# A change to a kernel

A Trainium2 kernel in Tile for eight cores. Each change is traced through the code before it is run; then its result is given, and at the end why.

## The inputs

From the reference program:

~~~python
kernel_name = 'mk_early_fusion_d1_tok_img768_r4_0e612b'
~~~

The reference program's inputs, by name, type and shape, before any split over the cores:

~~~text
x: bfloat16 [32, 3, 224, 224]
txt: bfloat16 [32, 77, 192]
L0_tok_W: bfloat16 [192, 3, 16, 16]
L0_tok_b: bfloat16 [192]
L0_attn_dw_w: bfloat16 [192, 1, 9]
L0_attn_pw_w: bfloat16 [12, 16, 16]
L0_attn_pw_b: bfloat16 [192]
L0_attn_ak_w: bfloat16 [12, 9, 16]
L0_attn_ak_b: bfloat16 [108]
L0_attn_pt_w: bfloat16 [192, 192]
L0_attn_pt_b: bfloat16 [192]
L0_ffn_Wg: bfloat16 [192, 8]
L0_ffn_W1: bfloat16 [8, 192, 1024]
L0_ffn_W2: bfloat16 [8, 512, 192]
~~~

## The kernel

This version passes the check below. Parts that the changes do not touch are left out, as marked.

~~~python
import numpy as np
import ml_dtypes
import concourse.bass as bass
import concourse.tile as tile
from concourse import mybir
from concourse.libnrt import PhysicalAddress
from concourse.replica_groups import get_dma_mask_from_physical
from concourse.libnrt import logical_to_physical_core_id
BF = mybir.dt.bfloat16
F32 = mybir.dt.float32
U32 = mybir.dt.uint32
I32 = mybir.dt.int32
ALU = mybir.AluOpType
ACTF = mybir.ActivationFunctionType
AX = mybir.AxisListType
NB = 4
L = 333
D = 192
T = 111
NT = 3
H = 12
KK = 9
IPG = 16
E = 8
HF = 512
CAP = int(1.2 * 32 * L / E)
REG = 768
CH = 256
RW = 196
BIG = 1 << 20
W = 400
def input_shard_spec():
    c = ("core_a", "core_b", "hbm")
    return {"x": (c, None, None, None), "txt": (c, None, None)}
def _hilbert(p):
    n = 1 << p
    pts = np.zeros((n * n, 2), dtype=np.int32)
    for d in range(n * n):
# ... lines 39 to 51 left out
        pts[d] = (x, y)
    return pts
def _consts():
    c = {}
# ... lines 56 to 85 left out
    c["mk"] = mk
    val = np.zeros((128, 256), np.float32)
    val[0, 0:T] = 1
    val[0, 128:256] = 1
    c["val"] = val
    io = np.tile(np.arange(8, dtype=np.float32), (128, 1))
    z = np.zeros((128, 3 * 384), np.float32)
    z[0:98] = c["pm"]
    a = np.concatenate([si, mk, io], axis=1)
    b2 = np.concatenate([z, ut, val], axis=1)
    return (np.ascontiguousarray(a).astype(ml_dtypes.bfloat16),
            np.ascontiguousarray(b2).astype(ml_dtypes.bfloat16))
BIAS = [0.02 * i for i in range(40)]
class Plan:
    HOP = 0.15
    def __init__(self, slots):
        self.free = {}
        self.slots = {k: [0.0] * n for k, n in slots.items()}
        self.done = {}
        self.live = []
        self.table = "exp"
        self.banks = list(range(slots["mm"]))
        self.cur = None
        self.fill = None
    def take(self):
        k = self.banks.pop(0)
        self.cur["banks"].append(k)
        return k
    def start(self, it):
        op = it["next"]
        if op[0] == "wait":
            if any(k not in self.done for k in op[1]):
                return None
            return max([it["t"]] + [self.done[k] for k in op[1]])
        if op[0] == "acq":
            h = sorted(self.slots[op[1]])
            return None if len(h) < op[2] else max(it["t"], h[op[2] - 1])
        if op[0] == "lat":
            return it["t"]
        return max(it["t"] + self.HOP, self.free.get(op[0], 0.0))
    def step(self, it):
        t = self.start(it)
# ... lines 128 to 130 left out
        elif op[0] == "lat":
            t += op[1]
        elif op[0] != "wait":
            if op[0] == "PE" and self.fill:
                self.fill(t - self.free["PE"])
            t += op[1]
            if len(op) > 2 and op[2] != self.table:
                t += 1.3
                self.table = op[2]
# ... lines 140 to 142 left out
    def pull(self, it):
        self.cur = it
        while True:
            op = it["next"] = next(it["g"], None)
            if op is not None and op[0] == "rel":
                if op[1] == "mm":
                    self.banks += it["banks"]
                    it["banks"] = []
                self.slots[op[1]] += [it["t"]] * op[2]
            elif op is not None and op[0] == "done":
                self.done[op[1]] = it["t"] + (op[2] if len(op) > 2 else 0.0)
            else:
                return
    def add(self, *gens):
        for pr, g in gens:
            it = {"g": g, "t": 0.0, "pr": pr, "banks": []}
            self.pull(it)
            self.live.append(it)
    def run(self, until=lambda: False):
        while not until():
            self.live = [it for it in self.live if it["next"] is not None]
            if not self.live:
                return
            c = [(self.start(it), i) for i, it in enumerate(self.live)]
            i = min((t + self.live[i]["pr"], i) for t, i in c if t is not None)[1]
            self.step(self.live[i])
def kernel(tc: tile.TileContext, ins: dict, outs: list) -> None:
# ... lines 170 to 172 left out
    V, A, G, P, S = nc.vector, nc.scalar, nc.gpsimd, nc.tensor, nc.sync
# ... lines 174 to 186 left out
    er = np.tile(np.arange(8, dtype=np.float32) * REG, (128, 1))
# ... lines 188 to 192 left out
    xd = [nc.dram_tensor(f"xd{q}", [E * REG, RW], BF) for q in range(2)]
    yd = [nc.dram_tensor(f"yd{q}", [2 * L * 2, 192], BF) for q in range(2)]
    import contextlib
    with contextlib.ExitStack() as es:
# ... lines 197 to 200 left out
        fk = es.enter_context(tc.sbuf_pool(name="ffn", bufs=3))
        f6 = es.enter_context(tc.sbuf_pool(name="ffn6", bufs=6))
        f4 = es.enter_context(tc.sbuf_pool(name="ffn4", bufs=4))
# ... lines 204 to 207 left out
        def ct(name, shape, dt=BF):
            return cp.tile(shape, dt, name=name)
        big = ct("big", [128, 8 * NB * NT * 192])
        RV = big[:].rearrange("p (r f) -> p r f", r=8)
        X = [big[:, b * 3136:(b + 1) * 3136].rearrange("p (h w) -> p h w", h=14) for b in range(NB)]
        Wn = big[:, 12544:14080].rearrange("p (c f) -> p c f", c=2)
        Wp = big[:, 14080:15616].rearrange("p (c j o) -> p c j o", c=2, j=8)
        WT = big[0:96, 16128:18176].rearrange("p (j o) -> p j o", j=8)
# ... lines 216 to 219 left out
        ident = si[:, 8:136]
# ... lines 221 to 223 left out
        def load_x(b, sh, eng):
            for c in range(3):
                eng.dma_start(X[b][48 * sh + c * 16:48 * sh + c * 16 + 16, :, 0:224 - 8 * sh],
                              xin[b, c].rearrange("(ph py) w -> py ph w", py=16)[:, :, 8 * sh:224])
        def shift_x(b):
            flat = big[:, b * 3136:(b + 1) * 3136]
            S.dma_start(flat[48:96, 0:3128], flat[0:48, 8:3136])
# ... lines 231 to 263 left out
        akn = ct("akn", [108, 16])
        G.dma_start(akn[:], ins["L0_attn_ak_w"].rearrange("h k i -> (h k) i"))
        ptn = ct("ptn", [128, 2, 192])
        A.dma_start(ptn[:, 0, :], ins["L0_attn_pt_w"][0:128])
        A.dma_start(ptn[0:64, 1, :], ins["L0_attn_pt_w"][128:192])
        with nc.allow_non_contiguous_dma(reason="small"):
            G.dma_start(pwb[:, 0:1], pb[0:128])
# ... lines 271 to 273 left out
        akbr = ct("akbr", [1, 108])
        G.dma_start(akbr[:], ins["L0_attn_ak_b"].rearrange("(o a) -> o a", o=1))
        ptbr = ct("ptbr", [1, 192])
        G.dma_start(ptbr[:], ins["L0_attn_pt_b"].rearrange("(o a) -> o a", o=1))
        tkt = ct("tkt", [128, 2, NT, 2], I32)
        S.dma_start(tkt[:], dr_tk.rearrange("p (a t k) -> p a t k", a=2, t=NT))
# ... lines 280 to 282 left out
        rmask = ct("rmask", [1, 128], F32)
        S.dma_start(rmask[:], dr_mask[bass.ds(pid, 1), :])
        WG = ct("WG", [128, 2, 8])
        G.memset(WG[0:64, 1, :], 0.0)
        S.dma_start(WG[:, 0, :], ins["L0_ffn_Wg"][0:128])
        S.dma_start(WG[64:128, 1, :], ins["L0_ffn_Wg"][128:192])
        HB = [ct(f"HB{b}", [128, NT, 192]) for b in range(NB)]
        XT0 = [ct(f"XT0_{b}", [128, W]) for b in range(NB)]
        XT1 = [ct(f"XT1_{q}", [128, W]) for q in range(NB // 2)]
        XN = [ct(f"XN{b}", [128, 640]) for b in range(NB)]
        H2 = HB
        XK = [ct(f"XK{b}", [128, NT, 2, RW]) for b in range(NB)]
# ... lines 295 to 302 left out
            V.memset(XK[b][:, :, :, 194:196], 0.0)
            G.tensor_copy(XK[b][:, :, :, 192:194].bitcast(I32), tkt[:, b % 2].unsqueeze(3))
        OSB = ct("OSB", [128, NB, NT, 192])
        mh = ct("mh", [128, NT], F32)
        V.memset(mh[:], -0.5)
        TT = NB * NT
        OH = ct("OH", [128, TT, 16])
        WW = ct("WW", [128, TT, 2], F32)
        PS = ct("PS", [128, TT, 16], F32)
        DS = ct("DS", [128, TT, 2], U32)
        MM = [pmm.tile([128, 512], F32, name=f"mm{i}") for i in range(4)]
        turn = [0, 0]
        plan = Plan({"mm": 4, "tp": 2, "ff": 2, "img": 3, "exp": 6, "xg": 4, "act": 4, "xs": 8, "pr": 4})
        for m in MM:
            V.memset(m[:], 0.0)
        def warm(us):
            if us > 0.4 and plan.banks:
                for _ in range(int(0.6 * us / 0.067)):
                    P.matmul(MM[plan.banks[0]][:, 0:128], lhsT=zz[:], rhs=zz[:], start=True, stop=True)
        plan.fill = warm
        def bank():
            return MM[plan.take()][:]
        def bank2():
            return bank().rearrange("p (a f) -> p a f", a=2)
        SL = [ct(f"SL{i}", [128, 2, 256]) for i in range(3)]
        for t_ in SL:
            G.memset(t_[:], 0.0)
        CW = ct("CW", [128, 9, 2, 128])
        AK = ct("AK", [128, 3, 108])
        AKB = ct("AKB", [128, 108])
        PTW = ct("PTW", [128, 3, 192])
        PTB = ct("PTB", [128, 192])
# ... lines 335 to 342 left out
        CA = {}
# ... lines 344 to 347 left out
        ET = mybir.EngineType
        with tc.manual_schedule(engines={ET.PE, ET.DVE}):
            for s in range(2):
                V.tensor_copy(Wp[:, :, :, 48 * s:48 * s + 48],
                              Wn.rearrange("p c (r s j) -> p c s j r", s=2, j=8)[:, :, s])
            for _ in range(44):
                P.matmul(MM[0][:, 0:128], lhsT=zz[:], rhs=zz[:], start=True, stop=True)
            for c in range(2):
                for h in range(2):
                    tp = ptp.tile([128, 1024], BF, name="tp")
                    for i in range(4):
                        P.transpose(tp[0:96, i * 128:(i + 1) * 128], Wp[:, c, 4 * h + i, :], ident)
                    V.tensor_copy(WT[:, 4 * h:4 * h + 4, c * 128:(c + 1) * 128], tp[0:96, 0:512].rearrange("p (j o) -> p j o", j=4))
            V.tensor_copy(tokbf[:], tokb[:])
        W1 = ct("W1", [128, E, 1024])
        W1c = ct("W1c", [128, E, 512])
        W2 = ct("W2", [128, E, 4, 192])
        for e in range(E):
            S.dma_start(W1[:, e, :], ins["L0_ffn_W1"][e, 0:128, :])
            S.dma_start(W1c[0:64, e, :], ins["L0_ffn_W1"][e, 128:192, 512:1024])
            S.dma_start(W1c[64:128, e, :], ins["L0_ffn_W1"][e, 128:192, 0:512])
            S.dma_start(W2[:, e, :, :], ins["L0_ffn_W2"][e].rearrange("(j p) d -> p j d", p=128))
        xz = ct("xz", [128, 3, RW])
        G.memset(xz[:], 0.0)
        G.memset(xz[:, :, 192:194].bitcast(I32), BIG)
        for q in range(2):
            S.dma_start(xd[q][:, :].rearrange("(p i r) w -> p i (r w)", i=16, r=3),
                        xz[:].rearrange("p r w -> p (r w)").unsqueeze(1).to_broadcast([128, 16, 3 * RW]))
        def layernorm(src, out_, nm):
            yield "DVE", 1.23
            st = sk.tile([128, NT, 6], F32, name="st" + nm)
            mv = sk.tile([128, NT, 2], F32, name="mv" + nm)
            for t in range(NT):
# ... lines 381 to 383 left out
            rs = sk.tile([128, NT], F32, name="rs" + nm)
            rv = sk.tile([128, NT], F32, name="rv" + nm)
# ... lines 386 to 389 left out
            nb = sk.tile([128, NT], F32, name="nb" + nm)
            V.scalar_tensor_tensor(nb[:], mv[:, :, 0], -1.0, rs[:], ALU.mult, ALU.mult)
            yield "ACT", 1.3
            for t in range(NT):
                A.activation(out_(t), src[:, t, :], ACTF.Identity, bias=nb[:, t:t + 1], scale=rs[:, t:t + 1])
        def three():
            x0, x1 = bank2(), bank2()
            r = [x0[:, 0, 0:192], x0[:, 1, 0:192], x1[:, 0, 0:192]]
            return tuple(r) + (x0[:, :, 0:192],)
        def evac3(dst, src):
            A.copy(dst[:, 0:2], src[3])
            A.copy(dst[:, 2], src[2])
        def front(b):
            yT = wk.tile([128, 2, 196], BF, name="yT")
            yield "wait", [f"x{b}"]
            yield "acq", "ff", 1
            yield "PE", 1.75
            yps = pff.tile([128, 512], F32, name="ff")
            xv = X[b][0:96].rearrange("p h (w j) -> p j h w", j=16)
# ... lines 409 to 413 left out
            for c in range(2):
                A.activation(yT[:, c, :], yps[:, c * 196:(c + 1) * 196], ACTF.Identity, bias=tokbf[:, c:c + 1])
            yield "rel", "ff", 1
            yield "acq", "tp", 1
            yield "PE", 0.35
            tp = ptp.tile([128, 1024], BF, name="tp")
            tpv = tp[0:98, 0:384].rearrange("p (a d) -> p a d", a=2)
# ... lines 421 to 423 left out
            yb = wk.tile([98, 2, 192], BF, name="yb")
# ... lines 425 to 441 left out
            for src, dst, r0, r1 in ((0, XT0[b], 0, 128), (lo, XT1[b // 2], qq, qq + 64)):
                yield "acq", "tp", 1
                yield "PE", 0.2
                tp = ptp.tile([128, 1024], BF, name="tp")
# ... lines 446 to 452 left out
        def prep():
            yield "wait", ["small"]
            yield "DVE", 0.55
            V.tensor_tensor(bdT[:, 0, :].rearrange("p (h i) -> p h i", i=16),
# ... lines 457 to 463 left out
            tp = ptp.tile([128, 1024], BF, name="tp")
# ... lines 465 to 481 left out
        def prep2():
            yield "wait", ["small2"]
            yield "acq", "tp", 1
            yield "PE", 0.6
            tp = ptp.tile([128, 1024], BF, name="tp")
# ... lines 487 to 506 left out
            tp = ptp.tile([128, 1024], BF, name="tp")
# ... lines 508 to 521 left out
        def conv(q):
            ca = ca_[q] = {}
            yield "wait", [f"front{2 * q}", "prepc"]
            for key, xt in (((0, XT0[2 * q])), ((1, XT0[2 * q + 1])), ((2, XT1[q]))):
                if key == 1:
                    yield "wait", [f"front{2 * q + 1}"]
                yield "acq", "ff", 1
                yield "PE", 1.5
                cps = pff.tile([128, 512], F32, name="ff")
# ... lines 531 to 540 left out
        def attn(b):
            q, p = b // 2, b % 2
            yield "wait", [f"front{2 * q}", f"front{2 * q + 1}", "prep"]
            yield "acq", "img", 1
            yield "acq", "mm", 2
# ... lines 546 to 552 left out
            vs = wk.tile([128, NT, 192], BF, name="vs")
            yield "ACT", 0.6
            evac3(vs, vps)
            yield "rel", "mm", 2
            yield "wait", [f"conv{q}"]
            ca = ca_[q]
            yield "acq", "mm", 1
# ... lines 560 to 567 left out
            mx = sk.tile([128, NT, 12], F32, name="mx")
            yield "DVE", 0.94
            V.tensor_reduce(mx[:], kps[:, 0:324].rearrange("p (t k h) -> p t h k", k=9, h=12), AX.X, ALU.max)
            ks = wk.tile([128, NT, 9, 12], F32, name="ks")
            V.tensor_tensor(ks[:], kview, mx[:].unsqueeze(2).to_broadcast([128, NT, 9, 12]), ALU.subtract)
            ex = wk.tile([128, NT, 9, 12], BF, name="ex")
# ... lines 574 to 577 left out
            sm = sk.tile([128, NT, 12], F32, name="sm")
            V.tensor_reduce(sm[:], ex[:].rearrange("p t k h -> p t h k"), AX.X, ALU.add)
            rc = sk.tile([128, NT, 12], BF, name="rc")
            with nc.allow_low_precision(reason="softmax weights are bf16"):
                V.reciprocal(rc[:], sm[:])
            wt = wk.tile([128, NT, 9, 12], BF, name="wt")
# ... lines 584 to 592 left out
            ws = wk.tile([128, 9, NT, 12], BF, name="ws")
# ... lines 594 to 599 left out
            P.matmul(aps[3], lhsT=ident, rhs=HB[b][:, 0:2, :].rearrange("p t (h d) -> p t d h", d=16), start=True, stop=False)
            P.matmul(aps[2], lhsT=ident, rhs=HB[b][:, 2, :].rearrange("p (h d) -> p d h", d=16), start=True, stop=False)
            last = [max(x for x in range(9) if ((6 - x) % 3 == 2) == w) for w in (False, True)]
            for u in range(NT):
                yield "acq", "pr", 1
                yield "DVE", 0.97
                pr = pk.tile([128, 9, 16, 12], BF, name="pr")
                V.tensor_tensor(pr[:], vs[:, u, :].rearrange("p (d h) -> p d h", h=12).unsqueeze(1).to_broadcast([128, 9, 16, 12]),
                                ws[:, :, u, :].unsqueeze(2).to_broadcast([128, 9, 16, 12]), ALU.mult)
                yield "PE", 0.95
                for k in range(9):
                    t = (u - k + 4) % 3
                    s = (t + k - 4 - u) // 3
                    P.matmul(aps[t], lhsT=si[:, 8 + s:136 + s], rhs=pr[:, k, :, :], start=False, stop=(u == 2 and k == last[t == 2]))
                yield "rel", "pr", 1
            yield "ACT", 0.6
            A.copy(H2[b][:, 0:2].rearrange("p t (h d) -> p t d h", d=16), aps[3].rearrange("p t (d h) -> p t d h", h=12))
            A.copy(H2[b][:, 2].rearrange("p (h d) -> p d h", d=16), aps[2].rearrange("p (d h) -> p d h", h=12))
            yield "rel", "img", 1
            yield "rel", "mm", 2
            yield from layernorm(H2[b], lambda t: XK[b][:, t, 0, 0:192], "2")
            x2 = wk.tile([128, 2, NT, 128], BF, name="x2")
            for c in range(2):
                yield "acq", "tp", 1
                yield "PE", 0.2
                tp = ptp.tile([128, 1024], BF, name="tp")
                for t in range(NT):
                    P.transpose(tp[:, t * 128:t * 128 + 128], XK[b][:, t, 0, c * 64:c * 64 + 128], ident)
                yield "ACT", 0.38
                A.copy(x2[:, c, :, :], tp[:, 0:384].rearrange("p (t n) -> p t n", t=NT))
                yield "rel", "tp", 1
            yield "acq", "mm", 1
            yield "PE", 0.2
            lps = bank()
            for t in range(NT):
# ... lines 635 to 637 left out
            lg = sk.tile([128, NT, 8], F32, name="lg")
            V.tensor_copy(lg[:], lps[:, 0:24].rearrange("p (t e) -> p t e", t=NT))
            m8 = sk.tile([128, NT, 8], F32, name="m8")
            i8 = sk.tile([128, NT, 8], U32, name="i8")
            for t in range(NT):
                V.max(m8[:, t, :], lg[:, t, :])
            for t in range(NT):
                V.max_index(i8[:, t, :], m8[:, t, :], lg[:, t, :])
            ts = slice(b * NT, (b + 1) * NT)
            fi = sk.tile([128, NT, 2], F32, name="fi")
            V.tensor_tensor(WW[:, ts, 0], m8[:, :, 1], m8[:, :, 0], ALU.subtract)
            V.tensor_copy(fi[:], i8[:, :, 0:2])
            oh = OH[:, ts, :].rearrange("p t (k e) -> p t k e", k=2)
            V.tensor_tensor(oh, fi[:].unsqueeze(3).to_broadcast([128, NT, 2, 8]),
                            io8.unsqueeze(1).unsqueeze(1).to_broadcast([128, NT, 2, 8]), ALU.is_equal)
            yield "rel", "mm", 1
            yield "acq", "mm", 1
            yield "PE", 0.25
            pps = bank()
            def rep(tt, n):
                return OH[0:T, tt, :].unsqueeze(1).to_broadcast([T, n, 16])
            mms = [(ut[0:T, 0:128], rep(b * NT + u, NT), 0) for u in range(NT)]
            mms += [(ident[0:T], rep(b * NT + u, NT - 1 - u), u + 1) for u in range(NT - 1)]
            if p:
                mms += [(ut[0:T, 128:256], rep((b - 1) * NT + u, NT), 0) for u in range(NT)]
            for i, (l_, r_, t0) in enumerate(mms):
                P.matmul(pps[:, t0 * 16:48], lhsT=l_, rhs=r_, start=(i == 0), stop=(i == len(mms) - 1))
            yield "DVE", 1.25
            V.tensor_copy(PS[:, ts, :], pps[:, 0:48].rearrange("p (t f) -> p t f", t=NT))
            sp = sk.tile([128, NT, 8], F32, name="sp")
            V.tensor_tensor(sp[:], PS[:, ts, 0:8], PS[:, ts, 8:16], ALU.add)
            V.tensor_tensor(sp[:], sp[:], ert.unsqueeze(1).to_broadcast([128, NT, 8]), ALU.add)
            sq = sk.tile([128, NT, 2, 8], F32, name="sq")
            V.tensor_tensor(sq[:], oh, sp[:].unsqueeze(2).to_broadcast([128, NT, 2, 8]), ALU.mult)
            sd = sk.tile([128, NT, 2], F32, name="sd")
            V.tensor_reduce(sd[:], sq[:], AX.X, ALU.add)
            V.tensor_copy(DS[:, ts, :], sd[:])
            yield "rel", "mm", 1
            yield "done", f"route{b}"
            yield "DVE", 0.25
            V.tensor_copy(XK[b][:, :, 1, 0:192], XK[b][:, :, 0, 0:192])
            for t in range(NT):
                for k in range(2):
                    yield "POOL", 0.95
                    i_ = G.indirect_dma_start(
                        xd[q][:, :], bass.IndirectOffsetOnAxis(ap=DS[0:T, b * NT + t, k:k + 1], axis=0),
                        XK[b][0:T, t, k, :], None)
                    tc.declare_no_dep(i_.ins, group=f"xd{q}", reason="slots are distinct")
                    tc.add_to_no_dep_group(f"xd{q}", i_.ins)
            yield "done", f"disp{b}", 2.0
        XS = {}
        def loads(q):
            yield "wait", [f"disp{2 * q}", f"disp{2 * q + 1}"]
            for e in range(E):
                yield "acq", "xs", 1
                yield "SP", 0.6
                xs = XS[(q, e)] = xk.tile([128, 2, RW], BF, name="xs")
                S.dma_start(xs[:], xd[q][e * REG:e * REG + CH, :].rearrange("(p c) w -> p c w", c=2))
                yield "done", f"load{q}{e}", 2.3
        ET = mybir.EngineType
        def load_counts(engines, ap):
            return nc.values_load_multi_w_load_instructions(
                ap, engines=engines, min_val=0, max_val=2 * L, skip_runtime_bounds_check_because="counts of tokens")[1]
        CN = ct("CN", [128, 2, 8], F32)
        FL = ct("FL", [1, 2, 24], F32)
        FI = ct("FI", [1, 2, 24], F32)
        FM = ct("FM", [1, 2, 8], F32)
        FE = ct("FE", [1, 2, 8], F32)
        FN = ct("FN", [1, 4], F32)
        VT = ct("VT", [1, 2, 2, 8], I32)
        VN = ct("VN", [1, 4], I32)
        CM = ct("CM", [1, 2, 8], I32)
        def counts(q):
            yield "wait", [f"route{2 * q}", f"route{2 * q + 1}"]
            yield "acq", "mm", 1
            yield "PE", 0.4
            cps = bank()
            for k in range(2):
                for t in range(6):
                    P.matmul(cps[:, 0:8], lhsT=ut[0:T, 128:256], rhs=OH[0:T, 6 * q + t, 8 * k:8 * k + 8],
                             start=(k == 0 and t == 0), stop=(k == 1 and t == 5))
            yield "DVE", 0.8
            V.tensor_copy(CN[:, q, :], cps[:, 0:8])
            hf = sk.tile([1, 8], F32, name="hf")
            V.tensor_scalar(hf[:], CN[0:1, q, :], 0.5, 0.25, ALU.mult, ALU.add)
            V.tensor_scalar(hf[:], hf[:], 1.0, 128.0, ALU.max, ALU.min)
            V.tensor_copy(CM[:, q, :], hf[:])
            yield "rel", "mm", 1
            yield "done", f"cnt{q}"
        def shapes(q):
            yield "wait", [f"disp{2 * q + 1}", f"cnt{q}"]
            for eng, ty in ((P, ET.PE), (A, ET.Activation)):
                yield "PE" if eng is P else "ACT", 1.4
                c = 2 if eng is P else 4
                vals = load_counts([ty], CM[0:1, q, 0:8])
                for e in range(0, E, 4):
                    eng.move_shape([eng.shape_register(8 * q + e + i) for i in range(4)],
                                   [[(1, vals[e + i]), (128, c)] for i in range(4)])
            yield "done", f"shape{q}"
        def listing():
            yield "wait", ["cnt0", "cnt1"]
            yield "DVE", 1.3
            V.tensor_tensor(FL[:].rearrange("p q (e m) -> p q e m", m=3), CN[0:1].unsqueeze(3).to_broadcast([1, 2, 8, 3]),
                            ert_[0:1, 8:32].rearrange("p (e m) -> p e m", m=3).unsqueeze(1).to_broadcast([1, 2, 8, 3]), ALU.is_gt)
            V.tensor_tensor(FI[:], FL[:], ert_[0:1, 32:56].unsqueeze(1).to_broadcast([1, 2, 24]), ALU.mult)
            V.tensor_reduce(FN[:, 0:2], FL[:], AX.X, ALU.add)
            for q in range(2):
                V.max(FM[:, q, :], FI[:, q, :])
            V.tensor_tensor(FN[:, 2:3], FN[:, 0:1], FN[:, 1:2], ALU.add)
            V.tensor_scalar(FE[:], FM[:], 1.0 / 3.0, -0.5, ALU.mult, ALU.add)
            V.tensor_copy(VN[:, 0:3], FN[:, 0:3])
            V.tensor_scalar(FE[:], FE[:], 0.0, None, ALU.max)
            V.tensor_copy(VT[:, :, 0, :], FM[:])
            V.tensor_copy(VT[:, :, 1, :], FE[:])
            yield "done", "list"
            yield "wait", ["shape1"]
            yield "PE", 0.1
            yield "done", "branch"
        def expert(q, e):
            yield "wait", [f"load{q}{e}", f"shape{q}"]
            xs = XS[(q, e)]
            SHP, SHA = P.shape_register(8 * q + e), A.shape_register(8 * q + e)
            yield "acq", "exp", 1
            yield "acq", "xg", 1
            yield "acq", "tp", 1
            yield "PE", 0.3
            tx = ptp.tile([128, 2, 512], BF, name="tp")
            for c in range(2):
                P.transpose(tx[:, 0, c * 128:(c + 1) * 128], xs[:, c, 0:128], ident)
                for r in (0, 64):
                    P.transpose(tx[r:r + 64, 1, c * 128:(c + 1) * 128], xs[:, c, 128:192], ident)
            yield "ACT", 0.5
            xg = f4.tile([128, 2, 256], BF, name="xg")
            A.copy(xg[:], tx[:, :, 0:256])
            yield "rel", "tp", 1
            yield "acq", "act", 1
            act = f4.tile([128, 4, 256], BF, name="act")
            for j2 in range(2):
                yield "acq", "ff", 1
                yield "acq", "mm", 1
                yield "PE", 0.6
                gp = pff.tile([128, 2, 256], F32, name="ff")
                hp = bank2()
                pair = ((gp, 512, 0), (hp, 0, 64))
                def cols(ap):
                    return ap.rearrange("p (c n) -> p c n", c=2).shape_from_register(SHP)
                for i in range(2):
                    for dst, off, r in pair:
                        j = (2 * j2 + i) * 128
                        P.matmul(dst[:, i, :], W1c[r:r + 64, e, j:j + 128], xg[r:r + 64, 1, :], start=(i == 0), stop=False)
                for i in range(2):
                    for dst, off, r in pair:
                        j = off + (2 * j2 + i) * 128
                        P.matmul(cols(dst[:, i, :]), W1[:, e, j:j + 128], cols(xg[:, 0, :]), start=False, stop=(i == 1))
                yield "ACT", 0.31, "silu"
                turn[1] += 1
                sl = SL[turn[1] % 3]
                A.activation(sl[:].rearrange("p i (c n) -> p (i c) n", c=2).shape_from_register(SHA),
                             gp[:].rearrange("p i (c n) -> p (i c) n", c=2).shape_from_register(SHA), ACTF.Silu)
                yield "rel", "ff", 1
                yield "DVE", 0.6
                V.tensor_tensor(act[:, 2 * j2:2 * j2 + 2, :], hp, sl[:], ALU.mult)
                yield "rel", "mm", 1
            yield "rel", "xg", 1
            yield "acq", "mm", 1
            yield "PE", 0.78
            yp = bank2()
            for c in range(2):
                for j in range(4):
                    P.matmul(yp[:, c, 0:192], lhsT=act[:, j, c * 128:(c + 1) * 128], rhs=W2[:, e, j, :],
                             start=(j == 0), stop=(j == 3))
            yield "DVE", 0.47
            ys = f6.tile([128, 2, 192], BF, name="ys")
            V.tensor_copy(ys[:], yp[:, :, 0:192])
            yield "rel", "act", 1
            yield "rel", "mm", 1
            for c in range(2):
                yield "POOL", 0.95
                i_ = G.indirect_dma_start(
                    yd[q][:, :], bass.IndirectOffsetOnAxis(ap=xs[:, c, 192:194].bitcast(U32), axis=0),
                    ys[:, c, :], None, oob_is_err=False)
                tc.declare_no_dep(i_.ins, group=f"yd{q}", reason="rows are distinct")
                tc.add_to_no_dep_group(f"yd{q}", i_.ins)
            yield "rel", "exp", 1
            yield "rel", "xs", 1
            yield "done", f"exp{q}{e}", 2.0
        vx = ct("vx", [128, 2, RW])
        vg = ct("vg", [128, 3, 256])
        G.memset(vg[:], 0.0)
        va = ct("va", [128, 4, 256])
        vl = ct("vl", [128, 256])
        vy = ct("vy", [128, 2, 192])
        man = [ET.PE, ET.Activation, ET.DVE, ET.Pool]
        def load_int(ap, hi):
            return nc.values_load(ap, min_val=0, max_val=hi, skip_runtime_bounds_check_because="computed in range")
        def overflow():
            v = load_int(VN[0:1, 2:3], 10)
            B0, B1 = [MM[i] for i in plan.banks[:2]]
            with tc.If(v > 0):
                for q in range(2):
                    n = load_int(VN[0:1, q:q + 1], 5)
                    with tc.For_i(0, n) as i:
                        c_ = load_int(VT[0:1, q, 0, bass.ds(i, 1)], 23)
                        e = load_int(VT[0:1, q, 1, bass.ds(i, 1)], 7)
                        rows = bass.ds(c_ * CH, CH)
                        G.dma_start(vx[:], xd[q][rows, :].rearrange("(p c) w -> p c w", c=2))
                        tx = B0[:].bitcast(BF).rearrange("p (h f) -> p h f", h=2)
                        for c in range(2):
                            P.transpose(tx[:, 0, c * 128:(c + 1) * 128], vx[:, c, 0:128], ident)
                            for r in (0, 64):
                                P.transpose(tx[r:r + 64, 1, c * 128:(c + 1) * 128], vx[:, c, 128:192], ident)
                        A.copy(vg[:, 0, :], tx[:, 0, 0:256])
                        A.copy(vg[0:64, 1, :], tx[0:64, 1, 0:256])
                        A.copy(vg[64:128, 2, :], tx[64:128, 1, 0:256])
                        for j in range(4):
                            for dst, off, r in ((B0, 512, 1), (B1, 0, 2)):
                                P.matmul(dst[:, 0:256], lhsT=W1[:, bass.ds(e, 1), off + j * 128:off + (j + 1) * 128].rearrange("p a f -> p (a f)"),
                                         rhs=vg[:, 0, :], start=True, stop=False)
                                P.matmul(dst[:, 0:256], lhsT=W1c[:, bass.ds(e, 1), j * 128:(j + 1) * 128].rearrange("p a f -> p (a f)"),
                                         rhs=vg[:, r, :], start=False, stop=True)
                            A.activation(vl[:], B0[:, 0:256], ACTF.Silu)
                            V.tensor_tensor(va[:, j, :], B1[:, 0:256], vl[:], ALU.mult)
                        yp = B0[:].rearrange("p (c f) -> p c f", c=2)
                        for c in range(2):
                            for j in range(4):
                                P.matmul(yp[:, c, 0:192], lhsT=va[:, j, c * 128:(c + 1) * 128],
                                         rhs=W2[:, bass.ds(e, 1), j, :].rearrange("p a f -> p (a f)"),
                                         start=(j == 0), stop=(j == 3))
                        V.tensor_copy(vy[:], yp[:, :, 0:192])
                        for c in range(2):
                            G.indirect_dma_start(
                                yd[q][:, :], bass.IndirectOffsetOnAxis(ap=vx[:, c, 192:194].bitcast(U32), axis=0),
                                vy[:, c, :], None, oob_is_err=False)
        WE = ct("WE", [128, TT, 2], F32)
        onef = ct("onef", [1, 128], F32)
        G.memset(onef[:], 1.0)
        def capacity():
            yield "wait", ["cnt0", "cnt1"]
            yield "acq", "mm", 1
            yield "PE", 0.4
            cps_ = bank()
            for t in range(TT):
# ... lines 880 to 886 left out
            V.tensor_tensor(cnt[:], ch[0:1, 0, :], ch[0:1, 1, :], ALU.add)
            yield "rel", "mm", 1
            every = ct("every", [1, 8, 16], F32)
            yield "ACT", 0.25, "silu"
            th = ct("th", [128, TT], F32)
            A.activation(th[:], WW[:, :, 0], ACTF.Tanh, scale=0.5)
            yield "DVE", 0.15
            V.tensor_scalar(WE[:, :, 1], th[:], 0.5, 0.5, ALU.mult, ALU.add)
            V.tensor_scalar(WE[:, :, 0], th[:], -0.5, 0.5, ALU.mult, ALU.add)
            yield "wait", ["disp3"]
            yield "POOL", 1.0
            cc = ccs[0] = es.enter_context(tc.collective(replica_groups=[list(range(8))], shared_outs=[every[:], RV], sems=4))
# ... lines 899 to 902 left out
            em = ct("em", [1, 8, 16], F32)
            V.tensor_tensor(em[:], every[:], rmask[:].rearrange("p (r f) -> p r f", r=8), ALU.mult)
            bs = ct("bs", [1, 16], F32)
            V.tensor_reduce(bs[:], em[:].rearrange("p r f -> p f r"), AX.X, ALU.add)
            yield "acq", "mm", 1
            yield "PE", 0.1
            bps = bank()
            P.matmul(bps[:, 0:16], lhsT=onef[:], rhs=bs[:], start=True, stop=True)
            yield "DVE", 1.75
            base = ct("base", [128, 2, 16], F32)
# ... lines 913 to 915 left out
            V.tensor_tensor(pos[:].rearrange("p (a t) f -> p a t f", a=2), PS[:].rearrange("p (a t) f -> p a t f", a=2),
                            base[:].unsqueeze(2).to_broadcast([128, 2, 6, 16]), ALU.add)
            V.tensor_tensor(pos[:], pos[:], OH[:], ALU.mult)
            kp = ct("kp", [128, TT, 2], F32)
            V.tensor_reduce(kp[:], pos[:].rearrange("p t (k e) -> p t k e", k=2), AX.X, ALU.add)
# ... lines 921 to 925 left out
        def combine(b):
            q, p = b // 2, b % 2
            yield "wait", ["over"] + [f"exp{q}{e}" for e in range(E)]
            yield "SP", 0.4
            yy = pk.tile([128, 9, 16, 12], BF, name="pr")[:].rearrange("p a b c -> p (a b c)")[:, 0:1152].rearrange("p (t k d) -> p t k d", t=NT, k=2)
            S.dma_start(yy[0:T].rearrange("p t k d -> p (t k d)"),
                        yd[q][p * 2 * L:(p + 1) * 2 * L, :].rearrange("(p r) d -> p (r d)", p=T))
            yield "lat", 2.2
            yield "wait", ["cap"]
            ac = wk.tile([128, NT, 192], BF, name="ac")
            yield "ACT", 1.04
            for t in range(NT):
                A.activation(yy[0:T, t, 1, :], yy[0:T, t, 1, :], ACTF.Copy, scale=WE[0:T, b * NT + t, 1:2])
            yield "DVE", 1.1
            for t in range(NT):
                V.scalar_tensor_tensor(ac[0:T, t, :], yy[0:T, t, 0, :], WE[0:T, b * NT + t, 0:1], H2[b][0:T, t, :], ALU.mult, ALU.add)
            yield "DVE", 0.4
            V.tensor_tensor(OSB[0:T, b], ac[0:T], yy[0:T, :, 1, :], ALU.add)
            yield "done", f"comb{b}"
        ov = out.rearrange("(r b) (p t) d -> b p r (t d)", b=NB, t=NT)
        def arms(engines):
            for arm in tc.SwitchCoreId(engines, n=256):
                me = arm.logical % 8
                l0 = arm.logical - me
                yield arm, me, [logical_to_physical_core_id(l0 + r, arm.node_id_4) for r in range(8)]
        def send(arm, me, phys, sem, b0, b1):
            pa = PhysicalAddress.from_phys(phys[0], node_id=arm.node_id_4)
            ccs[0].remote_dma(RV[0:T, me, b0 * 576:b1 * 576], OSB[0:T, b0:b1].rearrange("p b t d -> p (b t d)"),
                          remote_sem=ccs[0].sems[sem], pid=pa.pnc, routing_id=pa.rid,
                          dma_engine_mask=get_dma_mask_from_physical(phys[me], phys[0]))
        def store(phys, sem, b0, b1):
            tot = 0
            for r in range(1, 8):
                tot += bin(get_dma_mask_from_physical(phys[r], phys[0])).count("1")
            for b in range(b0, b1):
                S.dma_start(ov[b, :, 0], OSB[0:T, b].rearrange("p t d -> p (t d)"))
            ccs[0].wait_inc(ccs[0].sems[sem], tot, acquire=[RV[:, :, b0 * 576:b1 * 576]])
            for b in range(b0, b1):
                S.dma_start(ov[b, :, 1:8], RV[0:T, 1:8, b * 576:(b + 1) * 576])
        Pool, SP = mybir.EngineType.Pool, mybir.EngineType.SP
        def stream(*gens):
            for g in gens:
                yield from g
        ET = mybir.EngineType
        plan.done.update(x0=18.0, x1=22.3, x2=26.5, x3=27.5, small=18.0, small2=22.0)
        plan.free.update(PE=17.9, ACT=20.0, DVE=18.5, POOL=25.0)
        with tc.manual_schedule(engines=set(man)):
            gens = [front(0), front(1), prep(), prep2(), conv(0), attn(0), attn(1), front(2), front(3), conv(1),
                    attn(2), attn(3), counts(0), shapes(0), loads(0), *[expert(0, e) for e in range(E)],
                    counts(1), shapes(1), listing(), capacity(), loads(1), *[expert(1, e) for e in range(E)],
                    combine(0), combine(1), combine(2), combine(3)]
            plan.add(*zip(BIAS, gens))
            plan.run(lambda: "branch" in plan.done and len(plan.banks) >= 2)
        overflow()
        plan.done["over"] = 0.0
        with tc.manual_schedule(engines=set(man)):
            plan.run(lambda: "comb1" in plan.done)
        for arm, me, phys in arms([Pool, SP]):
            if me:
                send(arm, me, phys, 0, 0, 2)
            else:
                ccs[0].wait_entry_barrier(synchronizes=[RV])
                store(phys, 0, 0, 2)
        with tc.manual_schedule(engines=set(man)):
            plan.run()
        for arm, me, phys in arms([Pool, SP]):
            if me:
                send(arm, me, phys, 1, 2, 3)
                send(arm, me, phys, 2, 3, 4)
# ... lines 995 to 998 left out
~~~

## The check

Each version is built for the chip and then run in the instruction-level simulator with its race detector on. The run must end, and the outputs must be finite and agree with the reference within bounds. A version can fail by a data race, a semaphore race, a deadlock, NaN or inf, wrong values, a read of memory that it has not written, or a refusal by the build. The simulator fills memory that was never written with NaN and refuses most reads of bytes that still belong to an earlier tile. Tile gives a tile its slot at its first write; tiles of one tag take their slots in the order in which the code first writes them, while other ready work may be reordered; a deadlock over slots is found when the kernel is built.

## Change 1, to the kernel above

~~~diff
--- before.py
+++ after.py
@@ -95,7 +95,12 @@
     b2 = np.concatenate([z, ut, val], axis=1)
     return (np.ascontiguousarray(a).astype(ml_dtypes.bfloat16),
             np.ascontiguousarray(b2).astype(ml_dtypes.bfloat16))
-BIAS = [0.02 * i for i in range(40)]
+BIAS = [
+        0.749, 0.438, 0.741, 0.469, 0.408, 0.661, 0.523, 0.831, 0.628, 0.974, 0.708,
+        0.663, 1.255, 1.47, 1.502, 0.748, 0.905, 0.653, 0.65, 0.341, 0.641, 0.726,
+        0.651, 0.638, 0.784, 2.557, 0.832, 1.295, 0.537, 0.841, 0.734, 1.086, 0.784,
+        0.653, 0.774, 0.716, 0.758, 0.0, 0.671, 2.567,
+        ]
 class Plan:
     HOP = 0.15
     def __init__(self, slots):
@@ -312,7 +317,7 @@
         DS = ct("DS", [128, TT, 2], U32)
         MM = [pmm.tile([128, 512], F32, name=f"mm{i}") for i in range(4)]
         turn = [0, 0]
-        plan = Plan({"mm": 4, "tp": 2, "ff": 2, "img": 3, "exp": 6, "xg": 4, "act": 4, "xs": 8, "pr": 4})
+        plan = Plan({"mm": 4, "tp": 2, "ff": 2, "img": 3, "exp": 6, "xg": 4, "act": 3, "xs": 8, "pr": 4})
         for m in MM:
             V.memset(m[:], 0.0)
         def warm(us):
@@ -359,13 +364,12 @@
                         P.transpose(tp[0:96, i * 128:(i + 1) * 128], Wp[:, c, 4 * h + i, :], ident)
                     V.tensor_copy(WT[:, 4 * h:4 * h + 4, c * 128:(c + 1) * 128], tp[0:96, 0:512].rearrange("p (j o) -> p j o", j=4))
             V.tensor_copy(tokbf[:], tokb[:])
-        W1 = ct("W1", [128, E, 1024])
-        W1c = ct("W1c", [128, E, 512])
+        W1 = ct("W1", [128, E, 2, 1024])
+        G.memset(W1[0:64, :, 1, :], 0.0)
         W2 = ct("W2", [128, E, 4, 192])
         for e in range(E):
-            S.dma_start(W1[:, e, :], ins["L0_ffn_W1"][e, 0:128, :])
-            S.dma_start(W1c[0:64, e, :], ins["L0_ffn_W1"][e, 128:192, 512:1024])
-            S.dma_start(W1c[64:128, e, :], ins["L0_ffn_W1"][e, 128:192, 0:512])
+            S.dma_start(W1[:, e, 0, :], ins["L0_ffn_W1"][e, 0:128, :])
+            S.dma_start(W1[64:128, e, 1, :], ins["L0_ffn_W1"][e, 128:192, :])
             S.dma_start(W2[:, e, :, :], ins["L0_ffn_W2"][e].rearrange("(j p) d -> p j d", p=128))
         xz = ct("xz", [128, 3, RW])
         G.memset(xz[:], 0.0)
@@ -651,6 +655,9 @@
             V.tensor_tensor(oh, fi[:].unsqueeze(3).to_broadcast([128, NT, 2, 8]),
                             io8.unsqueeze(1).unsqueeze(1).to_broadcast([128, NT, 2, 8]), ALU.is_equal)
             yield "rel", "mm", 1
+            yield "done", f"oh{b}"
+            if p:
+                yield "wait", [f"oh{b - 1}"]
             yield "acq", "mm", 1
             yield "PE", 0.25
             pps = bank()
@@ -763,32 +770,28 @@
             yield "PE", 0.3
             tx = ptp.tile([128, 2, 512], BF, name="tp")
             for c in range(2):
-                P.transpose(tx[:, 0, c * 128:(c + 1) * 128], xs[:, c, 0:128], ident)
-                for r in (0, 64):
-                    P.transpose(tx[r:r + 64, 1, c * 128:(c + 1) * 128], xs[:, c, 128:192], ident)
+                for h in range(2):
+                    P.transpose(tx[:, h, c * 128:(c + 1) * 128], xs[:, c, h * 64:h * 64 + 128], ident)
             yield "ACT", 0.5
             xg = f4.tile([128, 2, 256], BF, name="xg")
             A.copy(xg[:], tx[:, :, 0:256])
             yield "rel", "tp", 1
             yield "acq", "act", 1
-            act = f4.tile([128, 4, 256], BF, name="act")
+            act = fk.tile([128, 4, 256], BF, name="act")
             for j2 in range(2):
                 yield "acq", "ff", 1
                 yield "acq", "mm", 1
-                yield "PE", 0.6
+                yield "PE", 0.7
                 gp = pff.tile([128, 2, 256], F32, name="ff")
                 hp = bank2()
-                pair = ((gp, 512, 0), (hp, 0, 64))
-                def cols(ap):
-                    return ap.rearrange("p (c n) -> p c n", c=2).shape_from_register(SHP)
-                for i in range(2):
-                    for dst, off, r in pair:
-                        j = (2 * j2 + i) * 128
-                        P.matmul(dst[:, i, :], W1c[r:r + 64, e, j:j + 128], xg[r:r + 64, 1, :], start=(i == 0), stop=False)
-                for i in range(2):
-                    for dst, off, r in pair:
-                        j = off + (2 * j2 + i) * 128
-                        P.matmul(cols(dst[:, i, :]), W1[:, e, j:j + 128], cols(xg[:, 0, :]), start=False, stop=(i == 1))
+                for dst, off in ((gp, 512), (hp, 0)):
+                    for i in range(2):
+                        j = 2 * j2 + i
+                        for c in range(2):
+                            P.matmul(dst[:, i, :].rearrange("p (c n) -> p c n", c=2).shape_from_register(SHP),
+                                     W1[:, e, c, off + j * 128:off + (j + 1) * 128],
+                                     xg[:, c, :].rearrange("p (c n) -> p c n", c=2).shape_from_register(SHP),
+                                     start=(c == 0), stop=(c == 1))
                 yield "ACT", 0.31, "silu"
                 turn[1] += 1
                 sl = SL[turn[1] % 3]
@@ -822,11 +825,11 @@
             yield "rel", "xs", 1
             yield "done", f"exp{q}{e}", 2.0
         vx = ct("vx", [128, 2, RW])
-        vg = ct("vg", [128, 3, 256])
-        G.memset(vg[:], 0.0)
-        va = ct("va", [128, 4, 256])
-        vl = ct("vl", [128, 256])
-        vy = ct("vy", [128, 2, 192])
+        spare = CW[:].rearrange("p a b c -> p (a b c)")
+        vg = spare[:, 0:512].rearrange("p (a f) -> p a f", a=2)
+        va = spare[:, 512:1536].rearrange("p (a f) -> p a f", a=4)
+        vl = spare[:, 1536:1792]
+        vy = spare[:, 1792:2176].rearrange("p (a f) -> p a f", a=2)
         man = [ET.PE, ET.Activation, ET.DVE, ET.Pool]
         def load_int(ap, hi):
             return nc.values_load(ap, min_val=0, max_val=hi, skip_runtime_bounds_check_because="computed in range")
@@ -843,27 +846,23 @@
                         G.dma_start(vx[:], xd[q][rows, :].rearrange("(p c) w -> p c w", c=2))
                         tx = B0[:].bitcast(BF).rearrange("p (h f) -> p h f", h=2)
                         for c in range(2):
-                            P.transpose(tx[:, 0, c * 128:(c + 1) * 128], vx[:, c, 0:128], ident)
-                            for r in (0, 64):
-                                P.transpose(tx[r:r + 64, 1, c * 128:(c + 1) * 128], vx[:, c, 128:192], ident)
-                        A.copy(vg[:, 0, :], tx[:, 0, 0:256])
-                        A.copy(vg[0:64, 1, :], tx[0:64, 1, 0:256])
-                        A.copy(vg[64:128, 2, :], tx[64:128, 1, 0:256])
+                            for h in range(2):
+                                P.transpose(tx[:, h, c * 128:(c + 1) * 128], vx[:, c, h * 64:h * 64 + 128], ident)
+                        A.copy(vg, tx[:, :, 0:256])
                         for j in range(4):
-                            for dst, off, r in ((B0, 512, 1), (B1, 0, 2)):
-                                P.matmul(dst[:, 0:256], lhsT=W1[:, bass.ds(e, 1), off + j * 128:off + (j + 1) * 128].rearrange("p a f -> p (a f)"),
-                                         rhs=vg[:, 0, :], start=True, stop=False)
-                                P.matmul(dst[:, 0:256], lhsT=W1c[:, bass.ds(e, 1), j * 128:(j + 1) * 128].rearrange("p a f -> p (a f)"),
-                                         rhs=vg[:, r, :], start=False, stop=True)
-                            A.activation(vl[:], B0[:, 0:256], ACTF.Silu)
-                            V.tensor_tensor(va[:, j, :], B1[:, 0:256], vl[:], ALU.mult)
+                            for dst, off in ((B0, 512), (B1, 0)):
+                                for c in range(2):
+                                    P.matmul(dst[:, 0:256], lhsT=W1[:, bass.ds(e, 1), c, off + j * 128:off + (j + 1) * 128].rearrange("p a f -> p (a f)"),
+                                             rhs=vg[:, c, :], start=(c == 0), stop=(c == 1))
+                            A.activation(vl, B0[:, 0:256], ACTF.Silu)
+                            V.tensor_tensor(va[:, j, :], B1[:, 0:256], vl, ALU.mult)
                         yp = B0[:].rearrange("p (c f) -> p c f", c=2)
                         for c in range(2):
                             for j in range(4):
                                 P.matmul(yp[:, c, 0:192], lhsT=va[:, j, c * 128:(c + 1) * 128],
                                          rhs=W2[:, bass.ds(e, 1), j, :].rearrange("p a f -> p (a f)"),
                                          start=(j == 0), stop=(j == 3))
-                        V.tensor_copy(vy[:], yp[:, :, 0:192])
+                        V.tensor_copy(vy, yp[:, :, 0:192])
                         for c in range(2):
                             G.indirect_dma_start(
                                 yd[q][:, :], bass.IndirectOffsetOnAxis(ap=vx[:, c, 192:194].bitcast(U32), axis=0),
@@ -979,7 +978,7 @@
         overflow()
         plan.done["over"] = 0.0
         with tc.manual_schedule(engines=set(man)):
-            plan.run(lambda: "comb1" in plan.done)
+            plan.run(lambda: "comb0" in plan.done and "comb1" in plan.done)
         for arm, me, phys in arms([Pool, SP]):
             if me:
                 send(arm, me, phys, 0, 0, 2)
~~~

### Trace

1. Hunks in order.
 - BIAS becomes 40 explicit priorities.
 - Plan slot "act" goes from 4 to 3.
 - W1 becomes [128, E, 2, 1024] with a GpSimd zero of rows 0:64 of half 1; W1c goes.
 - attn gains `done oh{b}` and, for odd b, a wait on `oh{b-1}`.
 - expert: second transposes become 128 wide, `act` moves from f4 to fk, and the up-projection has four register-shaped pairs per j2.
 - overflow: vg, va, vl, vy become views of CW; its transposes and matmuls follow the new W1.
 - The first post-overflow run stops on comb0 and comb1.

2. BIAS length. The rows hold 11 + 11 + 11 + 7 = 40. The generators number 10 (front(0) to conv(1)) + 5 + 8 + 5 + 8 + 4 = 40. `zip` drops none.

3. Does the new order break a producer? The combines get 0.758, 0.0, 0.671, 2.567, so combine(1) may precede combine(0). `send(arm, me, phys, 0, 0, 2)` reads OSB 0:2, and the new stop condition names both combines. attn(1) at 0.523 sits ahead of attn(0) at 0.661. Its prefix matmul reads `rep((b - 1) * NT + u, NT)`, which attn(0) writes in OH. `yield "wait", [f"oh{b - 1}"]` puts that emission after the write.

4. Can that new wait hold a resource in a cycle? Before it, attn has released img, its two banks, tp, and, by `yield "rel", "mm", 1`, the logits bank. attn(0) and attn(2) wait on no oh key. If attn(1), attn(0) and attn(3) hold the three img slots, attn(0) proceeds and attn(2) gets img after a release. No planner cycle appears in printed lines; attn's middle is partly left out.

5. act slots. `fk` has bufs=3 and the plan allows 3. Release follows emission of the yp matmuls, the last readers. A fourth act is first written only after another expert's readers are emitted. An expert waiting for act holds exp and xg; act holders need ff and mm, whose holders go on through ACT and DVE to their releases. f4 has bufs=4 for xg, whose plan count stays 4.

6. Space per partition.
 - W1 was 8·1024·2 = 16384 and W1c 8192; now W1 is 32768, so +8192.
 - vg 1536, va 2048, vl 512 and vy 768 go: −4864.
 - act goes from 4·2048 to 3·2048: −2048.
 - Net +1280 bytes. The total cannot be formed because allocations are left out.

7. W1 writers. `S.dma_start(W1[:, e, 0, :], ...)` fills all rows of half 0. `W1[64:128, e, 1, :]` receives 64 rows, source rows 128:192. `G.memset(W1[0:64, :, 1, :], 0.0)` fills the rest. The two half-1 writers are on disjoint partitions, and Tile orders both before the matmul.

8. Is the contraction right? For h=1 the transpose takes features 64:192, so xg[0:64, 1] holds features 64..127 and xg[64:128, 1] holds 128..191. The former meet zero weights, the latter W1 rows 128..191. The sum is half 0 (0..127) plus 128..191. Features are finite, so zero times them adds zero. The last slice is h=1: 64..191, inside RW = 196. Output tx[:, h, 0:256] is bf16; two halves of 512 bf16 make 2048 bytes, one bank.

9. Accumulation flags. For gp, i=0: c=0 start, c=1 stop. Then i=1 starts in the same bank and clears its written bits. The Trainium skill's PSUM page says first_mm clears the bank's bits, not data. Could i=0 lose a sum? Its c=1 matmul is already issued, and PSUM writes land in issue order. The loop `for i` outside `for c` closes it; hp at j2=1 is alike.

10. Register shapes. PE has [(1, n), (128, 2)]; dst[:, i, :] viewed as (c n) fits. ACT has [(1, n), (128, 4)]; (i c) has step 128, as 256 is twice 128. CM is clamped to 1..128. With count 3, 1.75 rounds to 2; with 4, 2.25 rounds to 2. Both engines load the same CM words after `cnt{q}`.

11. W1c matmuls used to write all 256 columns of gp and hp; now only n of each 128 are written. Are unwritten bytes read? The Silu reads gp through SHA, exactly the columns written: with n = 40, columns 0..39, 128..167, 256..295, 384..423. So a fresh ff tile's other bytes are not read. The DVE multiply reads hp whole. hp is a fixed MM tile and `V.memset(m[:], 0.0)` wrote all 512 columns, so stale columns hold zeros or earlier finite results. sl is whole too: `G.memset(t_[:], 0.0)` and older Silu values.

12. Can stale products reach an output? act column m becomes row m of yp through `lhsT=act[:, j, c*128:(c+1)*128]`, so garbage stays in its own row. Those slots lie past the expert's count, and their xd index words keep `BIG` from xz. With `oob_is_err=False` the scatter drops them. Could MM hold NaN bit patterns from overflow's bf16 view? tx covers fp32 columns 0:128 and 256:384 of B0; the later matmuls write 0:256 and yp c=1 writes 256:448. Both are overwritten in the same trip.

13. CW as scratch. It has 9·2·128 = 2304 elements; the views end at 2176 and do not overlap: 0, 512, 1536, 1792. Is CW still needed? overflow is emitted after "branch", which waits on shape1, hence disp3, attn(3) and conv1; conv0 is needed for disp0 and disp1, through cnt0 of listing. No printed use of CW follows, and Tile tracks the conv matmuls' reads before these writes.

14. Overflow operands. `A.copy(vg, tx[:, :, 0:256])` writes both 256-column halves, all 128 partitions. Each va[:, j, :] is written for j = 0..3 before the yp matmuls. Slice W1[:, ds(e,1), c, ...] is [128, 1, 128], flattened to [128, 128]; e ≤ 7 stays inside. B0 is rewritten by j=0 only after ACT's copy, and at j+1 after the Silu, by tracked dependencies. GpSimd touches no PSUM here.

15. Later listing (2.557) lets capacity run further before overflow. combine waits on "cap", so ccs[0] exists before the first send. Capacity's inner lines are left out and are not judged.

16. xs slots: eight loads of q=0 fill them, and q=1 loads acquire only after `rel xs`, emitted after both scatters. The reordered experts wait on their own `load{q}{e}`, so XS entries exist. The combine yy tiles follow every expert and all attn, so the pr slots they need have already lost their attn readers.

17. Weighing: no printed line gives an unordered access, unwritten read or lost sum. The riskiest new access is the whole-bank read of hp in `V.tensor_tensor(act[...], hp, sl[:], ALU.mult)`, closed by the MM memset and the BIG indices. Residual doubt lies in the new emission order through left-out lines and 1280 more bytes. The forecast is a pass.

Verdict before the run: it passes the check (chance of passing: 80 in 100).

### Result

The version passed the check.

## Why change 1 passed

A near version read memory that it had not written, or went out of bounds:

~~~text
concourse.bass_interp.WorkerFailure: Worker process crashed during simulation: 1 (exit code 1)
Worker 1 raised RuntimeError: Attempt to read data for sbuf tensor OSB_238 (id: 44) accessed memory that's uninitialized
~~~

From that version to this one:

~~~diff
--- before.py
+++ after.py
@@ -979,5 +979,5 @@
         plan.done["over"] = 0.0
         with tc.manual_schedule(engines=set(man)):
-            plan.run(lambda: "comb1" in plan.done)
+            plan.run(lambda: "comb0" in plan.done and "comb1" in plan.done)
         for arm, me, phys in arms([Pool, SP]):
             if me:
~~~

The easiest place to break was the first send. In the new BIAS, combine(0) has 0.758 and combine(1) has 0.0, and the planner picks the smallest start time plus bias, so combine(1) can finish before combine(0) has emitted its last add, `V.tensor_tensor(OSB[0:T, b], ac[0:T], yy[0:T, :, 1, :], ALU.add)`. The code then emits `send(arm, me, phys, 0, 0, 2)`, which reads `OSB[0:T, b0:b1]` for batches 0 and 1; core 0's `store(phys, 0, 0, 2)` reads the same batches.

Tile orders a read only behind writes already emitted. The line that keeps this right is `plan.run(lambda: "comb0" in plan.done and "comb1" in plan.done)`: each `done` follows its batch's add, so both batches are written before either read is traced.

The near version differs only there. It stopped on `"comb1" in plan.done`, and worker 1 raised that a read of `OSB_238` met uninitialized memory. Worker 1 is likely core 0, whose `me` is 0, so the read is likely that of `store`; the message names the tensor, not the instruction. The old BIAS rose by 0.02 per generator, putting combine(0) ahead of combine(1), which likely protected the single-key stop in the earlier kernel. The deciding rule, producer emitted before reader, comes from the code, and the message agrees.

On a chip. No chip run of this version is shown, and a pass in the simulator leaves that open.

The trace in hindsight. Step 3 decided it: it noted that combine(1) may precede combine(0), that the send reads OSB 0:2, and that the stop names both. Recounted and holding: 40 biases for 40 generators, net +1280 bytes, CW views ending at 2176 of 2304, fp32 columns 0:128 and 256:384 under tx.

Step 11 is false at "W1c matmuls used to write all 256 columns of gp and hp": together they wrote `dst[:, i, :]` for i = 0 and 1 of each tile, so 512 columns.

Step 16 is false at "The combine yy tiles follow every expert": `combine(b)` waits only on `exp{q}{e}` of its own q, so combine(0) and combine(1) need not follow the experts of q=1. Its conclusion on the pr slots still holds, because "over" is set after "branch", and listing reaches that only after `cnt0` and `cnt1`, which wait on all four routes. Step 13 ties conv0 to listing through disp0 and disp1, but `cnt0` waits on `route0` and `route1`; its conclusion holds through those.

The result settles the space doubt of step 6 and the emission order in the simulator. Step 4 rested on a partly omitted attn, step 13 on an omitted conv, and step 15 left capacity unjudged.

To carry over. When priorities of planned generators change, check that each stop condition before a later read is met only after every generator that writes the bytes read has emitted its writes, not only the one that used to finish last.
